# A change to a kernel

A Trainium2 kernel in raw Bass. Each change is traced through the code before it is run; then its result is given, and at the end why.

## The inputs

From the reference program:

~~~python
kernel_name = 'mk_dlrm_tower_d1_rec_r8_8037b9'
~~~

The reference program's inputs, by name, type and shape:

~~~text
dense_ctx: float32 [512, 16]
ids: int32 [512, 40]
tbl_0: float32 [12500, 32]
tbl_1: float32 [1000, 32]
tbl_2: float32 [1250, 32]
tbl_3: float32 [1250, 32]
tbl_4: float32 [12500, 32]
tbl_5: float32 [1000, 32]
tbl_6: float32 [12500, 32]
tbl_7: float32 [1250, 32]
tbl_8: float32 [125000, 32]
tbl_9: float32 [1250, 32]
tbl_10: float32 [1250, 32]
tbl_11: float32 [12500, 32]
tbl_12: float32 [1250, 32]
tbl_13: float32 [12500, 32]
tbl_14: float32 [1250, 32]
tbl_15: float32 [125000, 32]
tbl_16: float32 [125000, 32]
tbl_17: float32 [125000, 32]
tbl_18: float32 [1250, 32]
tbl_19: float32 [12500, 32]
tbl_20: float32 [12500, 32]
tbl_21: float32 [12500, 32]
tbl_22: float32 [125000, 32]
tbl_23: float32 [12500, 32]
tbl_24: float32 [1000, 32]
tbl_25: float32 [12500, 32]
tbl_26: float32 [1250, 32]
tbl_27: float32 [1000, 32]
tbl_28: float32 [12500, 32]
tbl_29: float32 [1250, 32]
tbl_30: float32 [1250, 32]
tbl_31: float32 [12500, 32]
tbl_32: float32 [1250, 32]
tbl_33: float32 [12500, 32]
tbl_34: float32 [125000, 32]
tbl_35: float32 [1000, 32]
tbl_36: float32 [1250, 32]
tbl_37: float32 [12500, 32]
tbl_38: float32 [1250, 32]
tbl_39: float32 [1250, 32]
W_top1: float32 [416, 512]
b_top1: float32 [512]
W_top2: float32 [512, 256]
b_top2: float32 [256]
W_top3: float32 [256, 1]
L0_rec_W0: float32 [200, 1600]
L0_rec_b0: float32 [200]
L0_rec_W1: float32 [200, 4000]
L0_rec_b1: float32 [200]
L0_rec_W2: float32 [200, 4000]
L0_rec_b2: float32 [200]
~~~

## The kernel

This version passes the check below. Parts that the changes do not touch are left out, as marked.

~~~python
from collections import namedtuple
from contextlib import ExitStack
import numpy as np
import concourse.bass as bass
from concourse import mybir
F32 = mybir.dt.float32
F32R = mybir.dt.float32r
I32 = mybir.dt.int32
ALU = mybir.AluOpType
ACT = mybir.ActivationFunctionType
FIELDS = 40
DIM = 32
LAYER = 200
HALF = LAYER // 2
DENSE = 16
TOP1, TOP2 = 512, 256
COLS = 256
BLOCK = COLS // DIM
CG = COLS // 128
DIM_HALF = DIM // CG
FLD_PART = 128 // (CG * BLOCK)
FLD_DMA = FIELDS // FLD_PART
SHIFTS = 3
TILES0 = (FIELDS // 2 + 1) // SHIFTS
PAIRS0 = SHIFTS * FIELDS
REPEATED = -(-(SHIFTS * TILES0 - 1) // FLD_PART)
ROWS_X = FIELDS + REPEATED * FLD_PART
HID_IN, FLD_IN = 25, 5
HID_OUT, FLD_OUT = HALF // HID_IN, FIELDS // FLD_IN
HID_MAIN = HID_IN - 1
MAIN = HID_MAIN * FLD_IN
PAIRS = HID_IN * FLD_IN
TILES = HID_OUT * FLD_OUT
GROUP = 4
FLD_HALVES = FLD_OUT // GROUP
GROUPS = TILES // GROUP
GROUPS0 = 2
TILE_BASE = (0, TILES0, TILES0 + TILES)
ALL_TILES = TILES0 + 2 * TILES
OPERAND_ROWS = (PAIRS0 + 1, PAIRS + 1, PAIRS + 1)
PRODUCT_RING, HEADS_RING = 6, 4
RING = 12
PREP_TILES = 5
EARLY_LOADS, AHEAD_LOADS = 5, 3
FIRST = 4
BUSY = 9
Q_PARTS = 4
Place = namedtuple("Place", "group ring slot parity")
def cin_kernel(nc, ids, table, w0a, w0b, w1, w2, dense_t, wt1z, wt1d, wt2, wt3, bt1, bt2,
               ident_in, sum16_in, ones_in, out):
    blocks = ids.shape[1] - 1
    batch = blocks * BLOCK
    duos = blocks // 2
    assert blocks >= 6
    last_groups = GROUPS0 + 2 * GROUPS
    def place(layer, block, odd=None):
        if odd is None:
            i = block + layer
            group = slot = 0
            for k in range(i):
                for lay, n in ((0, GROUPS0), (1, GROUPS), (2, GROUPS)):
                    if 0 <= k - lay < blocks:
                        group, slot = group + n, slot + 1
            for lay, n in ((0, GROUPS0), (1, GROUPS))[:layer]:
                if 0 <= i - lay < blocks:
                    group, slot = group + n, slot + 1
            return Place(group, group % RING, slot, slot % 2)
        at = place(layer, 4 + odd)
        return Place(block * last_groups + (at.group - (4 + odd) * last_groups), at.ring,
                     block * 3 + (at.slot - (4 + odd) * 3), at.parity)
    total_groups = blocks * last_groups
    total_slots = blocks * 3
    ctx = ExitStack()
    with ctx:
        def sb(name, shape, dt=F32):
            return ctx.enter_context(nc.sbuf_tensor(name, shape, dt))
        def ps(name, shape, dt=F32):
            return ctx.enter_context(nc.psum_tensor(name, shape, dt))
        def sem(name):
            return ctx.enter_context(nc.semaphore(name))
        x_rows = nc.dram_tensor("x_rows", [duos, 2 * ROWS_X, COLS], F32, kind="Internal").ap()
        with nc.sbuf_tensor("raw_weights", [128, ALL_TILES, 2 * LAYER], F32) as raw_weights:
# ... lines 83 to 87 left out
        with nc.sbuf_tensor("product", [128, PRODUCT_RING, GROUP, COLS], F32) as product:
# ... lines 89 to 117 left out
        swapped_loaded = [sem(f"swapped_loaded{n}") for n in range(2)]
        prep_added = sem("prep_added")
        weight_heads = sem("weight_heads")
        weight_tails = sem("weight_tails")
        ones_loaded = sem("ones_loaded")
        hid_ones_loaded = sem("hid_ones_loaded")
        rows_ready = sem("rows_ready")
        x_gathered = sem("x_gathered")
        first_gathered = [sem(f"first_gathered{b}") for b in range(FIRST)]
        x_stored = sem("x_stored")
        first_stored = [sem(f"first_stored{b}") for b in range(FIRST)]
        blocks_stored = sem("blocks_stored")
        pairs_loaded = sem("pairs_loaded")
        x_rep_loaded = [[sem(f"x_rep_loaded{p}{h}") for h in range(FLD_HALVES)] for p in range(2)]
        hid_loaded = [[sem(f"hid_loaded{n}{half}") for half in range(2)] for n in (1, 2)]
        products_made = sem("products_made")
        heads_made = sem("heads_made")
        tails_made = sem("tails_made")
        groups_used = sem("groups_used")
# ... lines 137 to 142 left out
        z_copied = sem("z_copied")
        hid_copied = [sem("hid_copied1"), sem("hid_copied2")]
        top_loaded = sem("top_loaded")
        top2_loaded = sem("top2_loaded")
# ... lines 147 to 153 left out
        PAIR_DMAS = 1 + SHIFTS
        X_REP_DMAS = 1 + GROUP
        HID_PART = HID_OUT // 2
        CONSTS = 6
        GATHERS, STORES = 16 * FLD_DMA, 16 * 2
        prep = [(0, GROUP, w0a[:, 0:GROUP, :]), (GROUP, TILES0 - GROUP, w0a[:, GROUP:TILES0, :])]
        for layer, w in ((1, w1), (2, w2)):
            for t in range(0, TILES, PREP_TILES):
                k = min(PREP_TILES, TILES - t)
                prep.append((TILE_BASE[layer] + t, k, w[:, t:t + k, :]))
        split_until = [2, 2 + -(-TILES // PREP_TILES), len(prep)]
        prep_loaded = [sem(f"prep_loaded{n}") for n in range(len(prep))]
        def split_after(i, layer=None, q=None):
            w1 = list(range(split_until[0], split_until[1]))
            w2 = list(range(split_until[1], split_until[2]))
            if i == "start":
                return list(range(split_until[0])) + w1[:3]
            if (i, layer) == (0, 0):
                return w1[3:4]
            if (i, layer) == (1, 1):
                return (w1[3 + q // 2:4 + q // 2] if q else []) + (w2[q // 2 - 2:q // 2 - 1] if q >= GROUPS // 2 else [])
            if (i, layer) == (2, 1):
                return w2[2 + q // 2:] if q == GROUPS - 2 else w2[2 + q // 2:3 + q // 2]
            return []
        def raw(n):
            t, k, _ = prep[n]
            return raw_weights[:, t:t + k, LAYER:2 * LAYER]
        def swapped(n):
            t, k, _ = prep[n]
            flat = hid_rep[n][:, :, :].rearrange("p a c -> p (a c)")
            return flat[:, 0:k * LAYER].rearrange("p (t o) -> p t o", o=LAYER)
        def slots_of(i, odd):
            slots = [(layer, where(layer, i, odd), i - layer) for layer in range(3)]
            if odd is None:
                before = [(layer, where(layer, i - 1, None), i - 1 - layer) for layer in range(3)]
                before = ([x for x in before if x[1]] or [None])[-1]
            else:
                at = slots[0][1]
                before = (2, Place(at.group - GROUPS, (at.ring - GROUPS) % RING, at.slot - 1, 1 - at.parity), i - 3)
            l0, l1, l2 = (x if x[1] else None for x in slots)
            return before, l0, l1, l2
        def above_zero(engine, semaphore, value):
            if not isinstance(value, int) or value > 0:
                engine.wait_ge(semaphore, value)
        def iterations(engine, step):
            for i in range(4):
                step(i, None)
            with engine.Fori(2, blocks // 2) as pair:
                step(pair * 2, 0)
                step(pair * 2 + 1, 1)
            step(blocks, None)
            step(blocks + 1, None)
        def where(layer, i, odd):
            if odd is None:
                return place(layer, i - layer) if 0 <= i - layer < blocks else None
            return place(layer, i - layer, (odd + layer) % 2)
        def dims(columns, c):
            return columns[:, c * 128:(c + 1) * 128]
        def group_tiles(layer, q):
            return TILES0 - GROUP if (layer, q) == (0, 1) else GROUP
        vector_slots = [place(0, 0).slot, place(1, blocks - 1).slot, place(2, blocks - 1).slot]
        block = ctx.enter_context(nc.Block())
        def stored_parts(b, buffer):
            rows = x_rows.rearrange("d (p r) c -> (d p) r c", p=2)[b, 0:ROWS_X, :]
            rows = rows.rearrange("(k f) (s j) -> (f s) k j", f=FLD_PART, j=DIM_HALF)
            return ((rows[:, 0:FLD_DMA, :], gathered[:, buffer, :, :]),
                    (rows[:, FLD_DMA:FLD_DMA + REPEATED, :], gathered[:, buffer, 0:REPEATED, :]))
        def block_rows(duo, parity, first, n):
            at = (parity % 2) * ROWS_X + first
            return x_rows[parity // 2:duos, :, :][duo, at:at + n, :]
        def hid_parts(n, g):
            parts = []
            for rows, first, maps in ((slice(0, MAIN), 0, HID_MAIN), (slice(MAIN, PAIRS), HID_MAIN, 1)):
                at = g * HID_IN + first
                parts.append((hid_rep[n][rows, g, :],
                              hid[n][at:at + maps, :].unsqueeze(1).to_broadcast([maps, FLD_IN, COLS])))
            return parts
        def pairs_parts(duo, parity):
            parts = [(x_pairs[0:PAIRS0, 0, :],
                      block_rows(duo, parity, 0, FIELDS).unsqueeze(1).to_broadcast([FIELDS, SHIFTS, COLS]))]
            for j in range(SHIFTS):
                rows = block_rows(duo, parity, j, FIELDS)
                parts.append((x_pairs[j:PAIRS0:SHIFTS, 1:1 + TILES0, :],
                              bass.AP(tensor=rows.tensor, offset=rows.offset,
                                      ap=[[COLS, FIELDS], [SHIFTS * COLS, TILES0], [1, COLS]])))
            return parts
        @block.sync
        def _(sp):
            def load_pairs(duo, parity):
                for part in pairs_parts(duo, parity):
                    sp.dma_start(*part).then_inc(pairs_loaded, 16)
            sp.dma_start(rows_all[:, :, :], ids).then_inc(ids_loaded, 16)
            for n in range(2):
                t, k, _ = prep[n]
                sp.dma_start(swapped(n), w0b[:, t:t + k, :]).then_inc(swapped_loaded[n], 16)
            for dst, src in ((ident[:, :], ident_in), (sum16[:, :], sum16_in), (z_t[HALF:HALF + DENSE, 0, :], dense_t),
                             (wt3_sb[:, :], wt3), (bt1_sb[:, :], bt1), (bt2_sb[:, :], bt2)):
                sp.dma_start(dst, src).then_inc(consts_loaded, 16)
            for row in (x_pairs[PAIRS0:PAIRS0 + 1, :, :].rearrange("p a c -> p (a c)"),
                        x_rep[PAIRS:PAIRS + 1, :, :, :].rearrange("p a b c -> p (a b c)")):
                sp.dma_start(row, ones_in[:, 0:row.shape[1]]).then_inc(ones_loaded, 16)
            def load_x_rep(duo, parity, half):
                groups = slice(half * GROUP, (half + 1) * GROUP)
                for g in reversed(range(half * GROUP, (half + 1) * GROUP)):
                    fields = block_rows(duo, parity, g * FLD_IN, FLD_IN)
                    sp.dma_start(x_rep[0:MAIN, parity, g, :],
                                 fields.unsqueeze(0).to_broadcast([HID_MAIN, FLD_IN, COLS])).then_inc(x_rep_loaded[parity][half], 16)
                rows = block_rows(duo, parity, half * GROUP * FLD_IN, FIELDS // FLD_HALVES)
                by_field = bass.AP(tensor=rows.tensor, offset=rows.offset,
                                   ap=[[COLS, FLD_IN], [FLD_IN * COLS, GROUP], [1, COLS]])
                sp.dma_start(x_rep[MAIN:PAIRS, parity, groups, :], by_field).then_inc(x_rep_loaded[parity][half], 16)
            sp.wait_ge(first_gathered[0], GATHERS)
            for part in stored_parts(0, 0)[:CG]:
                sp.dma_start(*part).then_inc(first_stored[0], 16)
            sp.wait_ge(first_stored[0], STORES)
            for part in pairs_parts(0, 0)[2:]:
                sp.dma_start(*part).then_inc(pairs_loaded, 16)
            sp.wait_ge(pairs_loaded, 16 * PAIR_DMAS)
            load_x_rep(0, 0, 0)
            sp.wait_ge(prep_added, 2)
            for n in range(2):
                row = hid_rep[n][PAIRS:PAIRS + 1, :, :].rearrange("p a c -> p (a c)")
                sp.dma_start(row, ones_in[:, 0:row.shape[1]]).then_inc(hid_ones_loaded, 16)
            def load_hid(n, groups=range(HID_OUT)):
                for g in groups:
                    for part in hid_parts(n, g):
                        sp.dma_start(*part).then_inc(hid_loaded[n][g // HID_PART], 16)
            def step(i, odd, duo=None):
                l0, l1, l2 = (where(layer, i, odd) for layer in range(3))
                whole = odd is not None
                parity = odd if whole else i % 2
                duo = duo if whole else i // 2
                if whole or i + 1 < blocks:
                    if whole:
                        sp.wait_ge(hid_copied[0], i + 1)
                    else:
                        sp.wait_ge(products_made, l0.group + GROUPS0)
                    if whole or i + 1 >= FIRST:
                        sp.wait_ge(blocks_stored, i + 1)
                    else:
                        sp.wait_ge(first_stored[i + 1], STORES)
                    load_pairs(duo, 1 + parity)
                if not whole and i == 0:
                    load_x_rep(0, 0, 1)
                if not whole and 0 < i < blocks and l2 is None:
                    for half in range(FLD_HALVES):
                        load_x_rep(duo, parity, half)
                if whole or i < blocks:
                    if not whole:
                        sp.wait_ge(hid_copied[0], i + 1)
                    if l1 is not None:
                        sp.wait_ge(products_made, l1.group + GROUPS)
                    load_hid(0, (0, 2, 3) if not whole and i == 0 else range(HID_OUT))
                    for half in range(FLD_HALVES) if l2 is not None else ():
                        sp.wait_ge(products_made, l2.group + (half + 1) * HID_OUT)
                        load_x_rep(duo, parity, half)
                if l1 is not None:
                    sp.wait_ge(hid_copied[1], i)
                    if l2 is not None:
                        sp.wait_ge(products_made, l2.group + GROUPS)
                    load_hid(1)
            for i in range(4):
# ... lines 316 to 320 left out
            step(blocks - 1, None)
            sp.wait_ge(products_made, place(0, blocks - 1).group + GROUPS0)
            sp.dma_start(wt1z_sb[0:HALF, :, :], wt1z).then_inc(top_loaded, 16)
            sp.dma_start(wt1z_sb[HALF:HALF + DENSE, 0, :], wt1d).then_inc(top_loaded, 16)
            step(blocks, None)
            sp.wait_ge(products_made, place(1, blocks - 1).group + GROUPS)
            sp.dma_start(wt2_sb, wt2).then_inc(top2_loaded, 16)
            sp.wait_ge(y_copied, 1)
# ... lines 329 to 331 left out
        def _(pool):
            def gather(buffer, k, rows, done):
                pool.indirect_dma_start(gathered[:, buffer, k, :], None, table,
                                        bass.IndirectOffsetOnAxis(rows, 0)).then_inc(done, 16)
            def add(s):
                if s in vector_slots:
                    return
                pool.wait_ge(acc_copied, s + 1)
                pool.dma_start(acc_copy[:, :, 0:LAYER], acc_copy[:, :, LAYER:2 * LAYER],
                               accum_op=ALU.add).then_inc(y_summed, 16)
            pool.wait_ge(rows_ready, 1)
            for b in range(FIRST):
                for k in range(FLD_DMA):
                    gather(b, k, rows_all[:, b, k:k + 1], first_gathered[b])
            for b in range(2, FIRST):
                pool.wait_ge(first_gathered[b], GATHERS)
                for part in stored_parts(b, b):
                    pool.dma_start(*part).then_inc(first_stored[b], 16)
            add(0)
            for b in range(1, FIRST):
                pool.wait_ge(first_stored[b], STORES)
            pool.memset(marker[:, 0:1], 0.0).then_inc(blocks_stored, FIRST - 1)
            pool.wait_ge(first_stored[0], STORES)
            for b in range(FIRST, blocks):
                first = 1 + (b - FIRST) * 3
                add(first)
                for k in range(FLD_DMA):
                    gather(0, k, rows_all[:, b, k:k + 1], x_gathered)
                pool.wait_ge(x_gathered, (b - (FIRST - 1)) * GATHERS)
                add(first + 1)
                add(first + 2)
                for part in stored_parts(b, 0):
                    pool.dma_start(*part).then_inc(x_stored, 16)
                pool.wait_ge(x_stored, (b - (FIRST - 1)) * STORES)
                pool.memset(marker[:, b:b + 1], 0.0).then_inc(blocks_stored, 1)
            for s in range(1 + (blocks - FIRST) * 3, total_slots):
                add(s)
        @block.scalar
        def _(act):
            loads = [0]
            def load_weights(until):
                while loads[0] < min(until, len(prep)):
                    n = loads[0]
                    act.dma_start(raw(n), prep[n][2]).then_inc(prep_loaded[n], 16)
                    loads[0] += 1
            def split_heads(*chunks_now):
                for n in chunks_now:
                    t, k, _ = prep[n]
                    if n < 2:
                        act.wait_ge(prep_added, n + 1)
                    else:
                        act.wait_ge(prep_loaded[n], 16)
                    act.activation(weights[:, t:t + k, 0:LAYER], raw(n), ACT.Copy).then_inc(weight_heads, 1)
                    if n >= split_until[1]:
                        load_weights(n + 1 + AHEAD_LOADS)
            load_weights(EARLY_LOADS)
            *before_store, before_pairs, behind_pairs = split_after("start")
            split_heads(*before_store)
            act.wait_ge(first_gathered[0], GATHERS)
            for part in stored_parts(0, 0)[CG:]:
                act.dma_start(*part).then_inc(first_stored[0], 16)
            split_heads(before_pairs)
            act.wait_ge(first_stored[0], STORES)
            for part in pairs_parts(0, 0)[:2]:
                act.dma_start(*part).then_inc(pairs_loaded, 16)
            split_heads(behind_pairs)
            act.wait_ge(first_gathered[1], GATHERS)
            for part in stored_parts(1, 1):
                act.dma_start(*part).then_inc(first_stored[1], 16)
            act.wait_ge(pairs_loaded, 16 * PAIR_DMAS)
            load_weights(split_until[0] + 4)
            def make_heads(layer, at, b, q):
                g, ring = at.group + q, (at.ring + q) % RING
                tiles = group_tiles(layer, q)
                act.wait_ge(products_made, g + 1)
                above_zero(act, groups_used, g - (HEADS_RING - 1))
                rows = OPERAND_ROWS[layer]
                act.activation(heads[0:rows, ring % HEADS_RING, 0:tiles, :], product[0:rows, ring % PRODUCT_RING, 0:tiles, :],
                               ACT.Copy).then_inc(heads_made, 1)
            def copy_acc(layer, at, b):
                act.wait_ge(groups_used, at.group + (GROUPS, GROUPS0)[layer == 0])
                above_zero(act, y_relued, at.slot)
                act.activation(acc_copy[:, :, :], acc[:, at.parity, :, 0:2 * LAYER], ACT.Copy).then_inc(acc_copied, 1)
            def relu(layer, at, b):
                if at.slot in vector_slots if isinstance(at.slot, int) else False:
                    act.wait_ge(halves_summed, vector_slots.index(at.slot) + 1)
                else:
                    act.wait_ge(y_summed, (at.slot - (isinstance(at.slot, int) and at.slot > vector_slots[1])) * 16)
                above_zero(act, y_turned, at.slot - 1)
                act.activation(y_relu[:, at.parity, :, :], acc_copy[:, :, 0:LAYER], ACT.Relu).then_inc(y_relued, 1)
            def copy_turned(layer, at, b):
                act.wait_ge(y_turned, at.slot + 1)
                cols = slice(b * BLOCK, (b + 1) * BLOCK) if isinstance(b, int) else bass.ds(b * BLOCK, BLOCK)
                if layer < 2:
                    for half in range(2):
                        above_zero(act, hid_loaded[layer][half], b * (32 * HID_PART))
                    act.activation(hid[layer][:, :], hid_ps[0:HALF, layer, 0:COLS], ACT.Copy).then_inc(hid_copied[layer], 1)
                    act.activation(z_t[0:HALF, layer, cols], z_ps[0:HALF, at.parity, 0:BLOCK], ACT.Copy).then_inc(z_copied, 1)
                else:
                    act.activation(z_t[0:HALF, 2:4, cols],
                                   z_ps[0:HALF, at.parity, 0:2 * BLOCK].rearrange("p (q b) -> p q b", q=2),
                                   ACT.Copy).then_inc(z_copied, 1)
            def last_heads_and_results(slot, previous):
                for q in range(3):
                    make_heads(*slot, q)
                copy_acc(*previous)
                relu(*previous)
                make_heads(*slot, 3)
                copy_turned(*previous)
                for q in range(4, GROUPS):
                    make_heads(*slot, q)
            def heads_and_results(slot, previous):
                for q in range(4):
                    make_heads(*slot, q)
                copy_acc(*previous)
                make_heads(*slot, 4)
                make_heads(*slot, 5)
                relu(*previous)
                make_heads(*slot, 6)
                make_heads(*slot, 7)
                copy_turned(*previous)
            def step(i, odd):
                before, l0, l1, l2 = slots_of(i, odd)
                first, second = (l1, l2) if l1 else (l2, None)
                if first and not l0:
                    heads_and_results(first, before)
                    if second:
                        last_heads_and_results(second, first)
                    return
                if before and before[0] == 0:
                    copy_acc(*before)
                    relu(*before)
                    copy_turned(*before)
                    act.wait_ge(hid_copied[0], 1)
                    for part in hid_parts(0, 1):
                        act.dma_start(*part).then_inc(hid_loaded[0][0], 16)
                    make_heads(*l0, 0)
                    make_heads(*l0, 1)
                    before = None
                    load_weights(split_until[1])
                elif l0:
                    make_heads(*l0, 0)
                    make_heads(*l0, 1)
                    split_heads(*(split_after(i, 0, 0) if odd is None else ()))
                def split_now(q):
                    return split_after(i, 1, q) if odd is None and l1 else ()
                split_heads(*split_now(0))
                for q in range(2) if first else ():
                    make_heads(*first, q)
                if odd is None and i == 1:
                    load_weights(split_until[1] + AHEAD_LOADS)
                if before:
                    copy_acc(*before)
                split_heads(*split_now(2))
                for q in range(2, 4) if first else ():
                    make_heads(*first, q)
                if before:
                    relu(*before)
                if l0 and first:
                    copy_acc(*l0)
                split_heads(*split_now(4))
                for q in range(4, 6) if first else ():
                    make_heads(*first, q)
                if before and (before[0] < 2 or not l0):
                    copy_turned(*before)
                    before = None
# ... lines 498 to 535 left out
        def _(dve):
            dve.wait_ge(ids_loaded, 16)
            dve.tensor_tensor(rows_all[:, 0:blocks, :], rows_all[:, 0:blocks, :],
                              rows_all[:, blocks:blocks + 1, :].to_broadcast([128, blocks, FLD_DMA]), ALU.add).then_inc(rows_ready, 1)
            def split_tails(*chunks_now):
                for n in chunks_now:
                    t, k, _ = prep[n]
                    dve.wait_ge(weight_heads, n + 1)
                    dve.tensor_tensor(weights[:, t:t + k, LAYER:2 * LAYER], raw(n),
                                      weights[:, t:t + k, 0:LAYER].bitcast(F32), ALU.subtract).then_inc(weight_tails, 1)
            for n in range(2):
                dve.wait_ge(prep_loaded[n], 16)
                dve.wait_ge(swapped_loaded[n], 16)
                dve.tensor_tensor(raw(n), raw(n), swapped(n), ALU.add).then_inc(prep_added, 1)
            split_tails(*split_after("start"))
            def make_products(layer, at, q, b, parity):
                g, place0 = at.group + q, (at.ring + q) % PRODUCT_RING
                rows = OPERAND_ROWS[layer]
                out = product[0:rows, place0:place0 + 2, :, :]
                if layer == 0:
                    dve.wait_ge(pairs_loaded, (b + 1) * (16 * PAIR_DMAS))
                    first = x_pairs[0:rows, 0, :].unsqueeze(1).to_broadcast([rows, TILES0, COLS])
                    second = x_pairs[0:rows, 1:1 + TILES0, :]
                    out = out.rearrange("p a b c -> p (a b) c")[:, 0:TILES0, :]
                else:
                    half, hid_block = q // HID_OUT, q % HID_OUT
                    if q < HID_OUT:
                        dve.wait_ge(hid_loaded[layer - 1][hid_block // HID_PART], (b + 1) * (32 * HID_PART))
                    if q == 0 and isinstance(b, int) and b == 0:
                        dve.wait_ge(hid_ones_loaded, 16 * 2)
                    if hid_block == 0 and layer == 1:
                        if isinstance(b, int):
                            dve.wait_ge(x_rep_loaded[parity][half], (b // 2 + 1) * (16 * X_REP_DMAS))
                        else:
                            dve.wait_ge(x_rep_loaded[parity][half], (b - parity + 2) * (8 * X_REP_DMAS))
                    shape = [rows, 2, GROUP, COLS]
                    first = hid_rep[layer - 1][0:rows, hid_block:hid_block + 2, :].unsqueeze(2).to_broadcast(shape)
                    second = x_rep[0:rows, parity, half * GROUP:(half + 1) * GROUP, :].unsqueeze(1).to_broadcast(shape)
                above_zero(dve, groups_used, g - (PRODUCT_RING - 2))
                if q == 0 and isinstance(b, int) and b == 0:
                    tiles = ((0, GROUP), (GROUP, TILES0)) if layer == 0 else ((0, 1), (1, 2))
                    for a, z in tiles:
                        dve.tensor_tensor(out[:, a:z], first[:, a:z], second[:, a:z], ALU.mult).then_inc(products_made, 1)
                    return
                dve.tensor_tensor(out, first, second, ALU.mult).then_inc(products_made, 2)
            def make_tails(layer, q, g, ring):
                tiles, rows = group_tiles(layer, q), OPERAND_ROWS[layer]
                dve.wait_ge(heads_made, g + 1)
                dve.tensor_tensor(tails[0:rows, ring % PRODUCT_RING, 0:tiles, :],
                                  product[0:rows, ring % PRODUCT_RING, 0:tiles, :],
                                  heads[0:rows, ring % HEADS_RING, 0:tiles, :].bitcast(F32),
                                  ALU.subtract).then_inc(tails_made, 1)
            previous = [None]
            def sum_halves(layer, at, b):
                dve.wait_ge(acc_copied, at.slot + 1)
                dve.tensor_tensor(acc_copy[:, :, 0:LAYER], acc_copy[:, :, 0:LAYER], acc_copy[:, :, LAYER:2 * LAYER],
                                  ALU.add).then_inc(halves_summed, 1)
            def fold(layer, at, b):
                first = HALF if layer < 2 else 0
                dve.wait_ge(y_relued, at.slot + 1)
                above_zero(dve, y_turned, at.slot - 1)
                dve.tensor_tensor(y_fold[:, at.parity, first:LAYER], y_relu[:, at.parity, 0, first:LAYER],
                                  y_relu[:, at.parity, 1, first:LAYER],
                                  ALU.add).then_inc(y_folded, 1)
            def make_previous_tails(g, ring, between=None):
                layer, q = previous[0]
                make_tails(layer, q, g - 2, (ring - 2) % RING)
                if between:
                    fold(*between)
                make_tails(layer, q + 1, g - 1, (ring - 1) % RING)
                previous[0] = None
            def step(i, odd):
                before, l0, l1, l2 = slots_of(i, odd)
                first, second = (l1, l2) if l1 else (l2, None)
                for layer in range(3):
                    at = where(layer, i, odd)
                    if at is None:
                        continue
                    parity = (i - layer) % 2 if odd is None else (odd + layer) % 2
                    for q in range(0, (GROUPS, GROUPS0)[layer == 0], 2):
                        last_turn = odd is None and i == blocks and layer == 2
                        if last_turn and q == 4:
                            sum_halves(*first)
                        make_products(layer, at, q, i - layer, parity)
                        if last_turn and q == 4:
                            fold(*first)
                        between = None
                        if first and layer == first[0] and q == 4 and before and before[0] > 0:
                            between = before
                        if second and layer == second[0] and q == 6 and not last_turn:
                            between = first
                        if previous[0]:
                            make_previous_tails(at.group + q, at.ring + q, between)
                            if l0 and first and layer == first[0] and q == 6:
                                fold(*l0)
                        previous[0] = (layer, q)
                        if odd is None and (i == 0 or i == 1 and (layer, q) in ((0, 0), (1, 0))):
                            make_previous_tails(at.group + 2, at.ring + 2)
                        if odd is None:
                            split_tails(*split_after(i, layer, q))
                if odd is None and i == 0:
                    sum_halves(*l0)
                    fold(*l0)
            dve.wait_ge(ones_loaded, 16 * 2)
            iterations(dve, step)
            make_previous_tails(total_groups, total_groups)
            sum_halves(2, place(2, blocks - 1), blocks - 1)
            fold(2, place(2, blocks - 1), blocks - 1)
        @block.tensor
        def _(pe):
            pe.wait_ge(consts_loaded, 16 * CONSTS)
            def accumulate(layer, at, b, q):
                g, ring = at.group + q, (at.ring + q) % RING
                rows, last_q = OPERAND_ROWS[layer], (GROUPS, GROUPS0)[layer == 0] - 1
                if isinstance(b, int) and b == 0:
                    pe.wait_ge(weight_tails, split_until[0] + q - 1 if layer == 0 else
                               split_until[layer - 1] + (GROUP * q + GROUP - 1) // PREP_TILES + 1)
                if q == 0:
                    above_zero(pe, acc_copied, at.slot - 1)
                pe.wait_ge(tails_made, g + 1)
                tiles = group_tiles(layer, q)
                for k in range(tiles):
                    w = weights[0:rows, TILE_BASE[layer] + GROUP * q + k, :]
                    for c in range(CG):
                        nc.tensor.matmul(acc[:, at.parity, c, 0:2 * LAYER], dims(heads[0:rows, ring % HEADS_RING, k, :], c), w,
                                         start=(q == 0 and k == 0), stop=False)
                        last = nc.tensor.matmul(acc[:, at.parity, c, LAYER:2 * LAYER], dims(tails[0:rows, ring % PRODUCT_RING, k, :], c),
                                                w[:, 0:LAYER], start=False, stop=(q == last_q and k == tiles - 1))
                last.then_inc(groups_used, 1)
            def turn(layer, at, b):
                pe.wait_ge(y_relued, at.slot + 1)
                above_zero(pe, z_copied, at.slot - 1)
                if layer < 2:
                    above_zero(pe, hid_copied[layer], b)
                    for c in range(CG):
                        nc.tensor.transpose(dims(hid_ps[0:HALF, layer, 0:COLS], c), y_relu[:, at.parity, c, 0:HALF],
                                            ident[:, :])
                pe.wait_ge(y_folded, at.slot + 1)
                for n, first in enumerate((HALF,) if layer < 2 else (0, HALF)):
                    last = nc.tensor.matmul(z_ps[0:HALF, at.parity, n * BLOCK:(n + 1) * BLOCK],
                                            y_fold[:, at.parity, first:first + HALF], sum16[:, :], start=True, stop=True)
                last.then_inc(y_turned, 1)
            def keep_busy(b):
                pe.wait_ge(pairs_loaded, (b + 1) * 16 * PAIR_DMAS)
                for _ in range(BUSY):
                    nc.tensor.matmul(hid_ps[:, 1, 0:128], ident[:, :], ident[:, :], start=True, stop=True)
            def step(i, odd):
                before, l0, l1, l2 = slots_of(i, odd)
                first, second = (l1, l2) if l1 else (l2, None)
                if before and before[0] == 0:
                    turn(*before)
                    before = None
                if odd is None and i < 2:
                    keep_busy(i)
                if l0:
                    accumulate(*l0, 0)
                    accumulate(*l0, 1)
                if l0 and first:
                    accumulate(*first, 0)
                    accumulate(*first, 1)
                if l0 and before and before[0] < 2:
                    turn(*before)
                    before = None
                for q in (range(2, 5) if l0 else range(4)) if first else ():
                    accumulate(*first, q)
                if before and not l0:
                    turn(*before)
                if l0 and before:
                    turn(*before)
                if l0 and first:
                    turn(*l0)
                for q in range(5 if l0 else 4, GROUPS) if first else ():
                    accumulate(*first, q)
                if second:
                    turn_at = 4 if l0 else 2
                    for q in range(turn_at):
                        accumulate(*second, q)
                    turn(*first)
                    for q in range(turn_at, GROUPS):
                        accumulate(*second, q)
            iterations(pe, step)
            def top1(t, parts, end=False):
                bank, cols = acc[:, t // CG, t % CG, 0:batch], slice(t * 128, (t + 1) * 128)
                for q in parts:
                    rows = HALF + DENSE if q == 0 else HALF
                    last = nc.tensor.matmul(bank, wt1z_sb[0:rows, q, cols], z_t[0:rows, q, :],
                                            start=(q == 0), stop=(q == Q_PARTS - 1))
                if end:
                    last.then_inc(top1_done, 1)
            last_slot = place(2, blocks - 1)
# ... lines 726 to 752 left out
    def arr(name):
        return np.asarray(inputs[name])
# ... lines 755 to 795 left out
def build(nc, packed, batch):
    def dram(name):
        a = packed[name]
        return nc.dram_tensor(f"in_{name}", a.shape, mybir.dt.from_np(a.dtype), kind="ExternalInput").ap()
    args = {name: dram(name) for name in packed}
    out = nc.dram_tensor("out_y", (batch, 1), F32, kind="ExternalOutput").ap()
    cin_kernel(nc, args["ids"], args["table"], args["w0a"], args["w0b"], args["w1"],
               args["w2"], args["dense_t"], args["wt1z"], args["wt1d"], args["wt2"], args["wt3"], args["bt1"],
               args["bt2"], args["ident"], args["sum16"], args["ones"], out)
def kernel(**inputs):
    import concourse.bacc as bacc
    from concourse.bass_utils import run_bass_kernel_spmd
    packed = lay_out(inputs)
    nc = bacc.Bacc("TRN2", target_bir_lowering=False, num_devices=1)
    build(nc, packed, packed["dense_t"].shape[1])
    r = run_bass_kernel_spmd(nc, [{f"in_{name}": a for name, a in packed.items()}], core_ids=[0])
    return r.results[0]["out_y"]
~~~

## The check

Each version is built for the chip and then run in the instruction-level simulator with its race detector on. The run must end, and the outputs must be finite and agree with the reference within bounds. A version can fail by a data race, a semaphore race, a deadlock, NaN or inf, wrong values, a read of memory that it has not written, or a refusal by the build. The simulator fills memory that was never written with NaN and refuses most reads of bytes that still belong to an earlier tile.

## Change 1, to the kernel above

~~~diff
--- before.py
+++ after.py
@@ -41,7 +41,7 @@
 PRODUCT_RING, HEADS_RING = 6, 4
 RING = 12
 PREP_TILES = 5
-EARLY_LOADS, AHEAD_LOADS = 5, 3
+EARLY_LOADS = 6
 FIRST = 4
 BUSY = 9
 Q_PARTS = 4
@@ -124,6 +124,7 @@
         rows_ready = sem("rows_ready")
         x_gathered = sem("x_gathered")
         first_gathered = [sem(f"first_gathered{b}") for b in range(FIRST)]
+        hid_first_loaded = sem("hid_first_loaded")
         x_stored = sem("x_stored")
         first_stored = [sem(f"first_stored{b}") for b in range(FIRST)]
         blocks_stored = sem("blocks_stored")
@@ -167,13 +168,13 @@
             w1 = list(range(split_until[0], split_until[1]))
             w2 = list(range(split_until[1], split_until[2]))
             if i == "start":
-                return list(range(split_until[0])) + w1[:3]
+                return list(range(split_until[0])) + w1[:4]
             if (i, layer) == (0, 0):
-                return w1[3:4]
-            if (i, layer) == (1, 1):
-                return (w1[3 + q // 2:4 + q // 2] if q else []) + (w2[q // 2 - 2:q // 2 - 1] if q >= GROUPS // 2 else [])
+                return w1[4:]
+            if (i, layer) == (2, 0):
+                return w2[:3]
             if (i, layer) == (2, 1):
-                return w2[2 + q // 2:] if q == GROUPS - 2 else w2[2 + q // 2:3 + q // 2]
+                return w2[3 + q // 2:4 + q // 2]
             return []
         def raw(n):
             t, k, _ = prep[n]
@@ -211,6 +212,8 @@
             return columns[:, c * 128:(c + 1) * 128]
         def group_tiles(layer, q):
             return TILES0 - GROUP if (layer, q) == (0, 1) else GROUP
+        def hid_count(n, half, b):
+            return (b + 1) * (32 * HID_PART) - 32 * ((n, half) == (0, 0))
         vector_slots = [place(0, 0).slot, place(1, blocks - 1).slot, place(2, blocks - 1).slot]
         block = ctx.enter_context(nc.Block())
         def stored_parts(b, buffer):
@@ -268,8 +271,14 @@
             sp.wait_ge(first_stored[0], STORES)
             for part in pairs_parts(0, 0)[2:]:
                 sp.dma_start(*part).then_inc(pairs_loaded, 16)
+            sp.wait_ge(first_gathered[1], GATHERS)
+            for part in stored_parts(1, 1):
+                sp.dma_start(*part).then_inc(first_stored[1], 16)
             sp.wait_ge(pairs_loaded, 16 * PAIR_DMAS)
-            load_x_rep(0, 0, 0)
+            def load_weights(first, end):
+                for n in range(first, end):
+                    sp.dma_start(raw(n), prep[n][2]).then_inc(prep_loaded[n], 16)
+            load_weights(EARLY_LOADS, split_until[1])
             sp.wait_ge(prep_added, 2)
             for n in range(2):
                 row = hid_rep[n][PAIRS:PAIRS + 1, :, :].rearrange("p a c -> p (a c)")
@@ -294,10 +303,12 @@
                         sp.wait_ge(first_stored[i + 1], STORES)
                     load_pairs(duo, 1 + parity)
                 if not whole and i == 0:
+                    load_x_rep(0, 0, 0)
                     load_x_rep(0, 0, 1)
                 if not whole and 0 < i < blocks and l2 is None:
                     for half in range(FLD_HALVES):
                         load_x_rep(duo, parity, half)
+                    load_weights(split_until[1], split_until[2])
                 if whole or i < blocks:
                     if not whole:
                         sp.wait_ge(hid_copied[0], i + 1)
@@ -348,6 +359,9 @@
                 for part in stored_parts(b, b):
                     pool.dma_start(*part).then_inc(first_stored[b], 16)
             add(0)
+            pool.wait_ge(hid_copied[0], 1)
+            for part in hid_parts(0, 1):
+                pool.dma_start(*part).then_inc(hid_first_loaded, 16)
             for b in range(1, FIRST):
                 pool.wait_ge(first_stored[b], STORES)
             pool.memset(marker[:, 0:1], 0.0).then_inc(blocks_stored, FIRST - 1)
@@ -368,12 +382,6 @@
                 add(s)
         @block.scalar
         def _(act):
-            loads = [0]
-            def load_weights(until):
-                while loads[0] < min(until, len(prep)):
-                    n = loads[0]
-                    act.dma_start(raw(n), prep[n][2]).then_inc(prep_loaded[n], 16)
-                    loads[0] += 1
             def split_heads(*chunks_now):
                 for n in chunks_now:
                     t, k, _ = prep[n]
@@ -382,9 +390,8 @@
                     else:
                         act.wait_ge(prep_loaded[n], 16)
                     act.activation(weights[:, t:t + k, 0:LAYER], raw(n), ACT.Copy).then_inc(weight_heads, 1)
-                    if n >= split_until[1]:
-                        load_weights(n + 1 + AHEAD_LOADS)
-            load_weights(EARLY_LOADS)
+            for n in range(EARLY_LOADS):
+                act.dma_start(raw(n), prep[n][2]).then_inc(prep_loaded[n], 16)
             *before_store, before_pairs, behind_pairs = split_after("start")
             split_heads(*before_store)
             act.wait_ge(first_gathered[0], GATHERS)
@@ -395,11 +402,6 @@
             for part in pairs_parts(0, 0)[:2]:
                 act.dma_start(*part).then_inc(pairs_loaded, 16)
             split_heads(behind_pairs)
-            act.wait_ge(first_gathered[1], GATHERS)
-            for part in stored_parts(1, 1):
-                act.dma_start(*part).then_inc(first_stored[1], 16)
-            act.wait_ge(pairs_loaded, 16 * PAIR_DMAS)
-            load_weights(split_until[0] + 4)
             def make_heads(layer, at, b, q):
                 g, ring = at.group + q, (at.ring + q) % RING
                 tiles = group_tiles(layer, q)
@@ -424,7 +426,8 @@
                 cols = slice(b * BLOCK, (b + 1) * BLOCK) if isinstance(b, int) else bass.ds(b * BLOCK, BLOCK)
                 if layer < 2:
                     for half in range(2):
-                        above_zero(act, hid_loaded[layer][half], b * (32 * HID_PART))
+                        if not isinstance(b, int) or b > 0:
+                            act.wait_ge(hid_loaded[layer][half], hid_count(layer, half, b - 1))
                     act.activation(hid[layer][:, :], hid_ps[0:HALF, layer, 0:COLS], ACT.Copy).then_inc(hid_copied[layer], 1)
                     act.activation(z_t[0:HALF, layer, cols], z_ps[0:HALF, at.parity, 0:BLOCK], ACT.Copy).then_inc(z_copied, 1)
                 else:
@@ -462,13 +465,9 @@
                     copy_acc(*before)
                     relu(*before)
                     copy_turned(*before)
-                    act.wait_ge(hid_copied[0], 1)
-                    for part in hid_parts(0, 1):
-                        act.dma_start(*part).then_inc(hid_loaded[0][0], 16)
                     make_heads(*l0, 0)
                     make_heads(*l0, 1)
                     before = None
-                    load_weights(split_until[1])
                 elif l0:
                     make_heads(*l0, 0)
                     make_heads(*l0, 1)
@@ -478,8 +477,6 @@
                 split_heads(*split_now(0))
                 for q in range(2) if first else ():
                     make_heads(*first, q)
-                if odd is None and i == 1:
-                    load_weights(split_until[1] + AHEAD_LOADS)
                 if before:
                     copy_acc(*before)
                 split_heads(*split_now(2))
@@ -560,9 +557,12 @@
                 else:
                     half, hid_block = q // HID_OUT, q % HID_OUT
                     if q < HID_OUT:
-                        dve.wait_ge(hid_loaded[layer - 1][hid_block // HID_PART], (b + 1) * (32 * HID_PART))
+                        dve.wait_ge(hid_loaded[layer - 1][hid_block // HID_PART],
+                                    hid_count(layer - 1, hid_block // HID_PART, b))
                     if q == 0 and isinstance(b, int) and b == 0:
                         dve.wait_ge(hid_ones_loaded, 16 * 2)
+                        if layer == 1:
+                            dve.wait_ge(hid_first_loaded, 32)
                     if hid_block == 0 and layer == 1:
                         if isinstance(b, int):
                             dve.wait_ge(x_rep_loaded[parity][half], (b // 2 + 1) * (16 * X_REP_DMAS))
@@ -620,7 +620,7 @@
                         if last_turn and q == 4:
                             fold(*first)
                         between = None
-                        if first and layer == first[0] and q == 4 and before and before[0] > 0:
+                        if first and layer == first[0] and q == (4 if l0 else 6) and before and before[0] > 0:
                             between = before
                         if second and layer == second[0] and q == 6 and not last_turn:
                             between = first
@@ -629,8 +629,8 @@
                             if l0 and first and layer == first[0] and q == 6:
                                 fold(*l0)
                         previous[0] = (layer, q)
-                        if odd is None and (i == 0 or i == 1 and (layer, q) in ((0, 0), (1, 0))):
-                            make_previous_tails(at.group + 2, at.ring + 2)
+                        if odd is None and (i, layer, q) in ((0, 0, 0), (1, 0, 0), (1, 1, 0), (2, 0, 0), (blocks, 2, GROUPS - 2)):
+                            make_previous_tails(at.group + q + 2, at.ring + q + 2)
                         if odd is None:
                             split_tails(*split_after(i, layer, q))
                 if odd is None and i == 0:
@@ -696,7 +696,7 @@
                 if l0 and before and before[0] < 2:
                     turn(*before)
                     before = None
-                for q in (range(2, 5) if l0 else range(4)) if first else ():
+                for q in (range(2, 5) if l0 else range(6)) if first else ():
                     accumulate(*first, q)
                 if before and not l0:
                     turn(*before)
@@ -704,7 +704,7 @@
                     turn(*before)
                 if l0 and first:
                     turn(*l0)
-                for q in range(5 if l0 else 4, GROUPS) if first else ():
+                for q in range(5 if l0 else 6, GROUPS) if first else ():
                     accumulate(*first, q)
                 if second:
                     turn_at = 4 if l0 else 2
~~~

### Trace

**1. Diff in order.**
- Constants: `EARLY_LOADS` 5→6, `AHEAD_LOADS` gone.
- New semaphore `hid_first_loaded`.
- `split_after`: chunks regrouped.
- `hid_count`: new wait values for `hid_loaded`.
- SP: takes over block 1's store and weight chunks 6..15; `load_x_rep(0,0,0)` moves into step 0.
- Pool: loads hid part g=1 of block 0.
- ACT: loses `load_weights`, block 1's store, the `pairs_loaded` wait and that hid load; `copy_turned` waits on `hid_count`.
- DVE: new waits; `between` at q 6 when `l0` is absent; new set of early tails.
- PE: range(6) before the turn when `l0` is absent.

**2. Chunk order.** TILES0=7, TILES=32, `prep` has 2+7+7=16 entries, `split_until`=[2,9,16]. "start" gives 0..5, (0,0) gives 6,7,8, (2,0) gives 9,10,11, and (2,1) gives 12,13,14,15 for q=0,2,4,6. DVE's `weight_heads >= n+1` needs ACT to use the same order. ACT calls split at start, after `l0`'s heads, and in `split_now(0/2/4)`; its q=6 call is in left-out lines, where the old schedule also had chunks. At i=1 nothing is due, so the `before[0] == 0` branch, which does not split, loses nothing. The orders agree.

**3. Are weights ready for PE?** Layer 1, block 0, q=7 waits `weight_tails` 2+31//5+1=9; nine are done in step 0. Layer 2, block 0 waits 10..16; DVE finishes chunk 15 during layer 1 of i=2, before layer 2's products. Satisfied.

**4. Who loads each chunk?** ACT loads 0..5. SP loads 6..8 at `load_weights(EARLY_LOADS, split_until[1])` and 9..15 at i=1, the only non-loop step with `0 < i < blocks and l2 is None`. Each chunk has its own semaphore, raised once and waited at 16. ACT's old helper is gone with every printed call. Aliases of `raw_weights` are in left-out lines and cannot be judged.

**5. Start-up cycle?** SP waits `first_gathered[0]` (Pool, after DVE's `rows_ready`), then stores both parts: `[:CG]` with CG=2 is the whole list, 32=STORES. ACT splits 0..4 using its own loads and `prep_added`, issues two pairs DMAs, then splits 5. SP issues the other two, waits `first_gathered[1]` (Pool has issued it), stores block 1, and sees `pairs_loaded` 64. DVE's start tails need only `weight_heads` 6. ACT's chunk 6 in step 0 follows SP's load, which depends on no step. No cycle.

**6. Removed ACT waits.** The `first_gathered[1]` wait guarded the store, and SP now has it before `stored_parts(1, 1)`. SP's step 0 waits `first_stored[1]` at 32 before block 1's `load_pairs`. ACT's `pairs_loaded` wait protected weight-load timing; ACT touches no `x_pairs` bytes afterwards. SP still waits for 64 itself before raising that semaphore for block 1, so no increment can stand in for another.

**7. `x_rep` half 0.** It is now loaded after `products_made >= 2`. Layer 0 reads only `x_pairs`. The first reader is layer 1 at i=1, behind `x_rep_loaded[0][0] >= 80`, five DMAs. Covered.

**8. Pool's hid load.** Does Pool hang at `wait_ge(hid_copied[0], 1)`? `add(0)` returns, since slot 0 is a vector slot. Gathers 0..3 and stores 2,3 were issued earlier. `hid_copied[0]` comes from ACT at i=1 through `halves_summed`, needing no Pool work. Then Pool reaches `add(1)`, needed only by the relu of slot 1.
Is the DMA legal? It is SBUF to SBUF, dim 0 carries the partitions, a source may repeat, and no PSUM is involved.
Overlap with `swapped(0)` in `hid_rep[0]`: DVE's read precedes `prep_added`, which ACT awaited before the hid copy. The ones row is partition 125, while the parts cover 0..124.

**9. Counts.** HID_PART=2, so a half gets 64 per block. Block 0's half 0 gets g=0 from SP, 32, plus 32 on `hid_first_loaded`. `hid_count(0,0,0)`=32, block 1 gives 96, block b gives 64(b+1)-32; the other three give 64(b+1). In the loop the same integer subtraction applies to a symbolic b. These match the increments.

**10. Suspicion: ACT overwrites `hid[0]` for block 1 while Pool's DMA still reads rows 25..49.** `copy_turned` waits only `hid_loaded` 32/64, not `hid_first_loaded`. In i=1 ACT first runs `make_heads(*first, 0)`, waiting `products_made >= 5`, and DVE makes that product only after `dve.wait_ge(hid_first_loaded, 32)`. The copy of `l0` comes later. By the same chain, SP's block 1 write to `hid_rep[0]` waits `products_made >= 12`. The second `hid_copied[0]` increment also follows Pool's wait. Ordered through DVE; both DMAs are counted in full.

**11. Early tails at (2,0,0).** Groups: i=1 has 2,3 and 4..11; i=2 starts with 12,13. DVE makes products 12,13 (`groups_used >= 8`), tails 10,11, then tails 12,13, needing heads 12,13, which need `groups_used` 9 and 10. Group 9 is q=5, whose tails were made at q=6 of i=1; PE's preceding turn of block 1 uses the `fold(*l0)` made there. Chunks 9..11 follow heads 13 on ACT, the same order as DVE. `previous` is None at (1,0), so no tails repeat. Products 16,17 need `groups_used` 12: tails 10,11 exist. Products 18,19 need 14: tails 12,13 exist. Chunk 13 on ACT follows `copy_acc(before)`, which needs 12. No cycle. For (0,0,0), (1,0,0), (1,1,0), q is 0, so the arguments equal the old ones.

**12. Drain, i=blocks, first (layer 1).** PE uses q 0..5, then turns `before`. DVE at q=6: products need q 0,1 used; tail 4, `fold(before)`, tail 5. ACT: heads 0..3, `copy_acc(before)`, heads 4,5, relu. Heads 5 need q≤1 used. The fold therefore obtains its relu, tail 5 follows, PE turns, and heads 6,7 need q≤3. `copy_turned` comes last. `previous` is (1,4), so `between` is executed.

**13. Drain, second (layer 2), and the last step.** At q=4 DVE's `sum_halves` and `fold` follow ACT's heads 0..2. PE turns first after q 0,1, whose tails were made at q=2. At q=6 tails 4,5, then early 6,7: heads 7 needs q≤3 used, and tails 2,3 were made at q=4. In step blocks+1 `previous` is None at q=0, which is skipped; q=6 folds `before`, and the final `make_previous_tails` has (2,6). PSUM reuse keeps its `z_copied` and `acc_copied` waits.

**14. Weighing.** No fault is found. The riskiest new access is Pool's read of `hid[0]` on its own semaphore, closed by `dve.wait_ge(hid_first_loaded, 32)` followed by ACT's `products_made` wait. The residual risk lies in the left-out ACT lines and allocations. The forecast is a pass.

Verdict before the run: it passes the check (chance of passing: 86 in 100).

### Result

The version passed the check. It also gave the right result on a Trainium2 chip.

## Why change 1 passed

A near version failed with a data race:

~~~text
RaceCondition: Single-core race (core 0)
READ(product) without proper synchronization with prior op WRITE(product) which is DVE instruction #1926, but this READ is only synchronized with DVE instructions through #1923.
Prior Instruction I-3522 : DVE TensorTensor out=[dt.float32@product_set+2048:[[6144, 126], [1, 2048]]] in=[dt.float32@hid_rep2_set+512:[[1024, 126], [256, 2], [0, 4], [1, 256]], dt.float32@x_rep_set+1024:[[4096, 126], [0, 2], [1, 1024]]] op=AluOpType.mult  update:S[products_made]+=2
[cut]
~~~

From that version to this one:

~~~diff
--- before.py
+++ after.py
@@ -631,5 +631,5 @@
                         previous[0] = (layer, q)
                         if odd is None and (i, layer, q) in ((0, 0, 0), (1, 0, 0), (1, 1, 0), (2, 0, 0), (blocks, 2, GROUPS - 2)):
-                            make_previous_tails(at.group + 2, at.ring + 2)
+                            make_previous_tails(at.group + q + 2, at.ring + q + 2)
                         if odd is None:
                             split_tails(*split_after(i, layer, q))
~~~

The easiest place to break is the early pair of tails at `(blocks, 2, GROUPS - 2)`, the one entry whose q is 6 and not 0. `make_previous_tails(at.group + q + 2, at.ring + q + 2)` makes `make_tails` wait `heads_made` for `at.group + 7`, then `at.group + 8`. ACT raises those counts only after `act.wait_ge(products_made, g + 1)`, so DVE's product write, ACT's copy and DVE's read form a chain.

With `at.group + 2` the waits were for `at.group + 1` and `at.group + 2`, long met. `PRODUCT_RING` is 6, so ring offset 0 names the same product slot as offset 6, the one just written. The message fits: its prior write reads `hid_rep2_set+512` (hid block 2) and `x_rep_set+1024` (half 1), which is q=6, raises `products_made` by 2, and the read is synchronized only through DVE instruction #1923, not #1926. The heads slot would also be wrong, offset 0 against 6 modulo 4 (values not run).

The rule comes from the message and from the Trainium skill's VectorE page: a read after a write on the same Vector engine needs synchronization, such as a semaphore. The other listed triples have q=0, where both forms agree.

The trace in hindsight. The forecast was right. Step 13 decides the near version's place: it takes the early tails as "6,7" and says "heads 7 needs q≤3 used", which is true (`at.group + 7 - 3` is `at.group + 4`). It never computes `at.group + q + 2` with q=6, so the added `q` is assumed; step 11 works out the arguments only for q=0. Step 10 closes the `hid[0]` overwrite by a real chain, counts 5 and 12 correct. Steps 2 and 4 and the position of the later copy of `l0` in step 10 lean on left-out ACT, SP or allocation lines. The pass settles those doubts for the simulator, and the chip gave the right result.

To carry over. When a software-pipelined helper is called early at a new step with a nonzero loop index, compute its group and ring arguments there: an old group number can land on the same ring slot while its wait is already met, leaving a same-engine Vector read unordered after the write.
